# Gated linear attention with adaptive LayerNorm and a quantized FFN

A Trainium2 kernel in raw Bass for eight cores, and a series of changes to it. Each change is traced through the code, then its result is given.

Each core handles one batch element of 2048 tokens, as four tiles of 512 or sixteen groups of 128. Five `Queue` objects hold the instructions of PE, DVE, ACT, POOL and SP; each entry carries tokens (a semaphore and a count) that `emit` turns into waits, and every DMA adds 16 to its slot's semaphore. The first phase normalises x, transposes it into h1 and accumulates the K-V products in PSUM banks 0 and 1. The second phase forms q and u, normalises each head, projects through wo, adds x, normalises again, quantizes and runs the FFN matmul. `fill` writes row_gbb to d_out, and POOL DMAs then add xr and h2 to it.

## The inputs

The reference program's inputs, by name, type and shape, before any split over the cores:

~~~text
L0_attn_x: float32 [8, 2048, 1024]
L0_attn_Wq: float32 [1024, 1024]
L0_attn_Wk: float32 [1024, 1024]
L0_attn_Wv: float32 [1024, 1024]
L0_attn_Wu: float32 [1024, 1024]
L0_attn_Wo: float32 [1024, 1024]
L0_ffn_weight: float32 [1024, 1024]
L0_ffn_bias: float32 [1024]
L0_c: float32 [8, 1024]
L0_wmod: float32 [1024, 6144]
~~~

## The kernel

This version passes the check below.

~~~python
import math
import numpy as np
import concourse.bass as bass
import concourse.mybir as mybir
from concourse.bass_utils import run_bass_kernel_spmd
F32 = mybir.dt.float32
BF16 = mybir.dt.bfloat16
F16 = mybir.dt.float16
AF = mybir.ActivationFunctionType
ALU = mybir.AluOpType
AX = mybir.AxisListType.X
D = 1024
T = 2048
NT = 4
NG = 16
NC = 8
HALF = 1536.0
UP = 1024.0
XR = 5
SR = 3
class Queue:
    def __init__(self, nc, name):
        self.sem = nc.alloc_semaphore("s_" + name)
        self.items = []
        self.n = 0
    def do(self, fn, *after, inc=True):
        self.items.append(([t for t in after if t is not None], fn, self.sem if inc else None, 1))
        if inc:
            self.n += 1
        return (self.sem, self.n)
    def dma(self, slot, out, in_, *after, add=False):
        slot.n += 16
        how = {"accum_op": ALU.add} if add else {}
        self.items.append(([t for t in after if t is not None],
                           lambda e: e.dma_start(out=out, in_=in_, **how), slot.sem, 16))
        return (slot.sem, slot.n)
    def emit(self, eng):
        seen = {}
        for after, fn, sem, step in self.items:
            need = {}
            for s, v in after:
                if v > need.get(s.name, (s, 0))[1]:
                    need[s.name] = (s, v)
            for s, v in need.values():
                if v > seen.get(s.name, 0):
                    eng.wait_ge(s, v)
                    seen[s.name] = v
            if fn is None:
                continue
            ins = fn(eng)
            if sem is not None:
                ins.then_inc(sem, step)
class Slot:
    def __init__(self, nc, name):
        self.sem = nc.alloc_semaphore("d_" + name)
        self.n = 0
def build_nc():
    nc = bass.Bass("TRN2", target_bir_lowering=False,
                   detect_race_conditions=False)
    def dram(name, shape, dt=F32, kind="ExternalInput"):
        return nc.dram_tensor(name, shape, dt, kind=kind)
    d_x = dram("x_tm", [T, D])
    d_w = {w: dram(w, [128, 2, NC, 512]) for w in ("wk", "wv", "wq", "wu")}
    d_wo = dram("wo", [128, NC, D])
    d_fw = dram("ffn_w", [128, NC, D])
    d_fb = dram("ffn_b", [1, D])
    d_c = dram("c_col", [128, NC])
    d_cr = dram("c_row", [1, D])
    d_wa = dram("wmod_a", [128, NC, 2 * D])
    d_wb = dram("wmod_b", [128, 4, NC, D])
    d_idb = dram("ident_bf", [128, 128], BF16)
    d_idh = dram("ident_h", [128, 128], F16)
    d_blk = dram("blocks_bf", [128, 128], BF16)
    d_out = dram("out_tm", [T, D], kind="ExternalOutput")
    BASE, CAP = 17440, 229368
    size = {F32: 4, BF16: 2, F16: 2}
    cur = [BASE]
    def sb(name, shape, dt=F32, at=None):
        nbytes = int(np.prod(shape[1:])) * size[dt]
        off = cur[0] if at is None else at
        if at is None:
            cur[0] = off + ((nbytes + 31) // 32) * 32
        assert off + nbytes <= CAP, f"SBUF overflow: {name} {off + nbytes - CAP}"
        return nc.alloc_sbuf_tensor_at(name, list(shape), dt, offset=off)
    h1_at = cur[0]
    h1 = sb("h1", [128, NT, NC, 512], BF16)
    wk_at = cur[0]
    wk = sb("wk_s", [128, 2, NC, 512], BF16)
    wv_at = cur[0]
    wv = sb("wv_s", [128, 2, NC, 512], BF16)
    wq_at = cur[0]
    wq = sb("wq_s", [128, 2, NC, 512], BF16)
    wu = sb("wu_s", [128, 2, NC, 512], BF16)
    wo = sb("wo_s", [128, NC, D], BF16)
    stage_at = cur[0]
    stage = [sb(f"stage{j}", [128, 2048]) for j in range(SR)]
    accb = sb("accb", [128, D])
    big = sb("big", [128, 512])
    row_g = sb("row_g", [128, D])
    rows_at = cur[0]
    row_cb = sb("row_cb", [128, D])
    row_sb = sb("row_sb", [128, D])
    row_gbb = sb("row_gbb", [128, D])
    xr = [sb(f"xr{j}", [128, D]) for j in range(XR)]
    tmp_at = cur[0]
    xh = [sb(f"xh{j}", [128, D], BF16) for j in range(4)]
    kT = [sb(f"kT{j}", [128, D], BF16) for j in range(4)]
    vT = [sb(f"vT{j}", [128, D], BF16) for j in range(4)]
    tmp_end = cur[0]
    wa = [sb(f"wa{j}", [128, 2048], at=wq_at + 8192 * j) for j in range(NC)]
    silr = sb("silr", [128, D], at=rows_at)
    junk = sb("junk", [128, D], at=rows_at + 4096)
    kT1 = [sb(f"kT1{j}", [128, D], BF16, at=h1_at + 24576 + 2048 * j) for j in range(4)]
    id_b = sb("id_b", [128, 128], BF16)
    id_h = sb("id_h", [128, 128], F16)
    blk = sb("blk", [128, 128], BF16)
    on_f = sb("on_f", [128, 128])
    c_col = sb("c_s", [128, NC])
    silc = sb("silc", [128, NC])
    sa_c = sb("sa_c", [128, NC])
    ca_c = sb("ca_c", [128, NC])
    ca1 = sb("ca1", [128, NC])
    ws_c = sb("ws_c", [128, NC])
    wm_c = sb("wm_c", [128, NC])
    wr_c = sb("wr_c", [128, NC])
    cst = sb("cst", [128, 4])
    halfc, nhalf, mhalf, upc = (cst[:, j:j + 1] for j in range(4))
    bn6 = [sb(f"bn6_{j}", [128, 12]) for j in range(4)]
    mv = [sb(f"mv{j}", [128, 2]) for j in range(4)]
    rt = [sb(f"rt{j}", [128, 1]) for j in range(4)]
    nmr = [sb(f"nmr{j}", [128, 1]) for j in range(4)]
    b6 = [sb(f"b6_{j}", [128, 12]) for j in range(2)]
    m2 = [sb(f"m2_{j}", [128, 2]) for j in range(2)]
    s2 = [sb(f"s2_{j}", [128, 2]) for j in range(2)]
    sq = [sb(f"sq_{j}", [128, 1]) for j in range(2)]
    nm = [sb(f"nm_{j}", [128, 1]) for j in range(2)]
    ve = [sb(f"ve{j}", [128, 1]) for j in range(2)]
    r2 = [sb(f"r2_{j}", [128, 1]) for j in range(2)]
    am = [sb(f"am{j}", [128, 1]) for j in range(2)]
    xs = [sb(f"xs{j}", [128, 1]) for j in range(4)]
    rs = [sb(f"rs{j}", [128, 1]) for j in range(2)]
    kv_bd = sb("kv_bd", [128, NC, 128], BF16)
    fq = sb("fq", [128, NC, D], BF16, at=wk_at)
    q_s = sb("q_s", [128, NC, 512], BF16, at=wv_at)
    u_s = [sb("u_s0", [128, NC, 512], BF16, at=wv_at + 8192),
           sb("u_s1", [128, NC, 512], BF16, at=tmp_at + 8192)]
    wi = [sb(f"wi{j}", [128, D], F16, at=tmp_at + 2048 * j) for j in range(8)]
    xq = [sb(f"xq{j}", [128, D], F16, at=stage_at + 16384 + 2048 * j) for j in range(2)]
    xqT = [sb(f"xqT{j}", [128, NC, 128], BF16, at=stage_at + 20480 + 2048 * j) for j in range(2)]
    osq = [sb(f"osq{j}", [128, 512], BF16, at=tmp_at + 16384 + 1024 * j) for j in range(2)]
    rn = [sb(f"rn{j}", [128, 512], F32, at=tmp_at + 18432 + 2048 * j) for j in range(2)]
    scr = sb("scr", [128, D], BF16, at=tmp_at + 22528)
    assert tmp_at + 24576 <= tmp_end
    h2 = [sb(f"h2_{j}", [128, D], F32, at=stage_at + 4096 * j) for j in range(4)]
    pb = [nc.alloc_psum_tensor(f"pb{i}", [128, 512], F32) for i in range(8)]
    def bank16(i, dt=BF16):
        return pb[i][:].bitcast(dt)
    PE, DVE, ACT, POOL, SP = (Queue(nc, n) for n in ("pe", "dve", "act", "pool", "sp"))
    sl_x = {POOL: [Slot(nc, f"x{j}") for j in range(XR)],
            SP: [Slot(nc, f"xb{j}") for j in range(XR)]}
    sl_f = [Slot(nc, f"fill{j}") for j in range(NT)]
    sl_o = [Slot(nc, f"o{j}") for j in range(XR)]
    sl_y = [Slot(nc, f"y{j}") for j in range(4)]
    sl_s = [Slot(nc, f"st{j}") for j in range(SR)]
    sl_a = [Slot(nc, f"a{j}") for j in range(NC)]
    sl_w = {(w, hf): Slot(nc, f"{w}{hf}") for w in ("wk", "wv", "wq", "wu") for hf in range(2)}
    sl_c = Slot(nc, "const")
    sl_k = Slot(nc, "const2")
    sl_r = Slot(nc, "crow")
    sl_b = Slot(nc, "bias")
    x_tok = {}
    x_free = {}
    def load_x(q, key, g, after):
        s = key % XR
        x_tok[key] = q.dma(sl_x[q][s], xr[s][:],
                           bass.AP(d_x, g * 128 * D, [[D, 128], [1, D]]), *after)
    w_tok = {}
    def load_w(w, dst, hf, *after):
        w_tok[w, hf] = POOL.dma(sl_w[w, hf], dst[:, hf],
                                bass.AP(d_w[w], hf * NC * 512,
                                        [[2 * NC * 512, 128], [512, NC], [1, 512]]), *after)
    st_n = [0]
    st_tok = {}
    st_free = {}
    wa_free = {}
    def load_stage(src, off, row, *after):
        n = st_n[0]
        st_n[0] += 1
        st_tok[n] = SP.dma(sl_s[n % SR], stage[n % SR][:],
                           bass.AP(src, off, [[row, 128], [1, 2048]]),
                           st_free.get(n - SR), wa_free[NC - 1], *after)
        return n
    t_c = SP.dma(sl_c, c_col[:], d_c.ap())
    t_cr = SP.dma(sl_r, silr[:], bass.AP(d_cr, 0, [[0, 128], [1, D]]))
    SP.dma(sl_k, id_b[:], d_idb.ap())
    SP.dma(sl_k, id_h[:], d_idh.ap())
    t_const = SP.dma(sl_k, blk[:], d_blk.ap())
    wa_tok = [SP.dma(sl_a[dc], wa[dc][:],
                     bass.AP(d_wa, dc * 2 * D, [[NC * 2 * D, 128], [1, 2048]])) for dc in range(NC)]
    t_ones = DVE.do(lambda e: e.memset(on_f[:], 1.0))
    t_half = DVE.do(lambda e: e.memset(halfc, HALF))
    t_half = DVE.do(lambda e: e.memset(nhalf, -HALF))
    t_up = DVE.do(lambda e: e.memset(upc, math.log(UP)))
    t_mh = DVE.do(lambda e: e.memset(mhalf, -0.5))
    t_kvz = DVE.do(lambda e: e.memset(kv_bd[:], 0.0))
    t_silr = ACT.do(lambda e: e.activation(out=silr[:], in_=silr[:], func=AF.Silu), t_cr)
    t_silc = ACT.do(lambda e: e.activation(out=silc[:], in_=c_col[:], func=AF.Silu), t_c)
    for g in range(4):
        load_x(POOL, g, g, ())
    load_w("wk", wk, 0, wa_tok[4])
    load_w("wk", wk, 1)
    xh_tok = {}
    tp_tok = {}
    ev_tok = {}
    t_mod_a = [None]
    def xhat(g):
        i, j = divmod(g, 4)
        x = xr[g % XR]
        for hf in range(2):
            t = DVE.do(lambda e, hf=hf: e.bn_stats(
                out=bn6[j][:, 6 * hf:6 * hf + 6], in_=x[:, 512 * hf:512 * hf + 512]), x_tok[g])
        t = DVE.do(lambda e: e.bn_aggr(out=mv[j][:], in_=bn6[j][:]), t)
        t = DVE.do(lambda e: e.tensor_scalar_add(out=rt[j][:], in0=mv[j][:, 1:2], scalar1=1e-5),
                   t, xh_tok.get(g - 4))
        t = DVE.do(lambda e: e.reciprocal(out=rt[j][:], in_=rt[j][:]), t)
        t = ACT.do(lambda e: e.activation(out=rt[j][:], in_=rt[j][:], func=AF.Sqrt), t)
        t = DVE.do(lambda e: e.scalar_tensor_tensor(out=nmr[j][:], in0=mv[j][:, 0:1], scalar=-1.0,
                                                    in1=rt[j][:], op0=ALU.mult, op1=ALU.mult), t)
        xh_tok[g] = x_free[g] = ACT.do(lambda e: e.activation(
            out=xh[j][:], in_=x[:], func=AF.Identity, scale=rt[j][:, 0:1], bias=nmr[j][:, 0:1]),
            t, tp_tok.get((i - 1, 3)))
    def transp(i, c):
        bank = bank16(2 + c % 2)
        for d in range(2):
            dc = 2 * c + d
            for j in range(4):
                tp = PE.do(lambda e, d=d, dc=dc, j=j: e.transpose(
                    out=bank[:, 512 * d + 128 * j:512 * d + 128 * j + 128],
                    in_=xh[j][:, 128 * dc:128 * dc + 128], identity=id_b[:]),
                    xh_tok[4 * i + j], t_const,
                    ev_tok.get((i, 2 * c - 3)) if c >= 2 else ev_tok.get((i - 1, 2 * c + 5)),
                    inc=(d == 1 and j == 3))
        tp_tok[i, c] = tp
        if i == 0:
            t = ACT.do(lambda e: e.copy(
                out=h1[:, i, 2 * c:2 * c + 2],
                in_=bank.rearrange("p (c o) -> p c o", c=2)), tp)
            ev_tok[i, 2 * c] = ev_tok[i, 2 * c + 1] = t
            return
        for d in range(2):
            dc = 2 * c + d
            ev_tok[i, dc] = ACT.do(lambda e, d=d, dc=dc: e.activation(
                out=h1[:, i, dc], in_=bank[:, 512 * d:512 * d + 512], func=AF.Identity,
                scale=ca1[:, dc:dc + 1], bias=sa_c[:, dc:dc + 1]), tp, t_mod_a[0],
                kv_tok.get((1, 3)) if i == 3 else None)
    ring = {"banks": [4, 5, 6], "n": 0, "free": {}}
    def take():
        b = ring["banks"][ring["n"] % len(ring["banks"])]
        ring["n"] += 1
        return b, ring["free"].get(b)
    def mm8(lhs, rhs, bank, *after, each=None):
        for dc in range(NC):
            t = PE.do(lambda e, dc=dc: e.matmul(pb[bank][:], lhs(dc), rhs(dc),
                                                start=(dc == 0), stop=(dc == NC - 1)),
                      *after, each(dc) if each else None, inc=(dc == NC - 1))
        return t
    k_tok, v_tok, kv_tok = {}, {}, {}
    kp_tok, vp_tok = {}, {}
    def kbuf(i, j):
        return kT1[j] if i == 1 else kT[j]
    def kproj(i, hf, j):
        b, free = take()
        t = kp_tok[i] = mm8(lambda dc: h1[:, i, dc, 128 * j:128 * j + 128], lambda dc: wk[:, hf, dc],
                            b, free, w_tok["wk", hf], each=lambda dc: ev_tok[i, dc])
        k_tok[i, j] = ring["free"][b] = ACT.do(lambda e: e.activation(
            out=kbuf(i, j)[:, 512 * hf:512 * hf + 512], in_=pb[b][:], func=AF.Relu, scale=0.125),
            t, kv_tok.get((0 if i == 2 else i - 1, j)) if i != 1 else None)
    def vproj(i, hf, j):
        b, free = take()
        t = vp_tok[i] = mm8(lambda dc: h1[:, i, dc, 128 * j:128 * j + 128], lambda dc: wv[:, hf, dc],
                            b, free, w_tok["wv", hf])
        v_tok[i, j] = ring["free"][b] = ACT.do(lambda e: e.copy(
            out=vT[j][:, 512 * hf:512 * hf + 512], in_=pb[b][:]), t, kv_tok.get((i - 1, j)))
    def kvprod(i, j):
        for p in range(NC):
            t = PE.do(lambda e, p=p: e.matmul(
                pb[p // 4][:, 128 * (p % 4):128 * (p % 4) + 128],
                kbuf(i, j)[:, 128 * p:128 * p + 128], vT[j][:, 128 * p:128 * p + 128],
                start=(i == 0 and j == 0 and p % 4 == 0),
                stop=(i == NT - 1 and j == 3 and p % 4 == 3)),
                k_tok[i, j], v_tok[i, j], inc=(p == NC - 1))
        kv_tok[i, j] = t
    b7 = [None]
    row_tok = {}
    t_acc = [None]
    acc_free = [None]
    big_free = [None]
    fold_tok = [None]
    t_gate = [None]
    def mod_piece(v, c):
        n = load_stage(d_wb, (v * NC + 2 * c) * D, 4 * NC * D, t_gate[0])
        s = stage[n % SR]
        for d in range(2):
            dc = 2 * c + d
            if dc == 0:
                t = DVE.do(lambda e, d=d: e.tensor_scalar(
                    out=accb[:], in0=s[:, 1024 * d:1024 * d + 1024], scalar1=silc[:, 0:1],
                    scalar2=None, op0=ALU.mult), st_tok[n], acc_free[0])
            else:
                t = DVE.do(lambda e, d=d, dc=dc: e.scalar_tensor_tensor(
                    out=accb[:], in0=s[:, 1024 * d:1024 * d + 1024], scalar=silc[:, dc:dc + 1],
                    in1=accb[:], op0=ALU.mult, op1=ALU.add), st_tok[n], t_acc[0])
            t_acc[0] = t
        st_free[n] = t
    def mod_row(v, hf):
        sl = slice(512 * hf, 512 * hf + 512)
        t = PE.do(lambda e: e.matmul(pb[7][:], on_f[:], accb[:, sl], start=True, stop=True),
                  t_acc[0], t_ones, b7[0])
        acc_free[0] = t
        if v == 1:
            t = DVE.do(lambda e: e.tensor_copy(out=row_sb[:, sl], in_=pb[7][:]), t)
        elif v == 2:
            t = DVE.do(lambda e: e.tensor_scalar_add(out=row_cb[:, sl], in0=pb[7][:], scalar1=1.0), t)
        else:
            dst = row_g[:, sl]
            t1 = DVE.do(lambda e: e.tensor_scalar(out=dst, in0=pb[7][:], scalar1=0.0, scalar2=2.0,
                                                  op0=ALU.is_ge, op1=ALU.mult), t, fold_tok[0])
            t2 = DVE.do(lambda e: e.scalar_tensor_tensor(out=big[:], in0=dst, scalar=1.0, in1=pb[7][:],
                                                         op0=ALU.subtract, op1=ALU.mult),
                        t1, big_free[0])
            t1 = DVE.do(lambda e: e.tensor_scalar_max(out=big[:], in0=big[:], scalar1=0.25), t2)
            t = DVE.do(lambda e: e.scalar_tensor_tensor(out=dst, in0=dst, scalar=1.0, in1=big[:],
                                                        op0=ALU.subtract, op1=ALU.mult), t1)
            b7[0] = t2
            row_tok[v, hf] = t
            big_free[0] = t
            return
        b7[0] = t
        row_tok[v, hf] = t
    def wo_piece(c):
        n = load_stage(d_wo, 2 * c * D, NC * D)
        s = stage[n % SR]
        for d in range(2):
            t = DVE.do(lambda e, d=d: e.tensor_tensor(
                out=wo[:, 2 * c + d], in0=s[:, 1024 * d:1024 * d + 1024], in1=row_g[:], op=ALU.mult),
                st_tok[n], row_tok[0, 0], row_tok[0, 1])
        st_free[n] = t
        fold_tok[0] = t
    fw_n, fw_tok, wi_free, fq_tok = {}, {}, {}, {}
    def ffn_quant(ec):
        c, d = divmod(ec, 2)
        if d == 0:
            fw_n[c] = load_stage(d_fw, 2 * c * D, NC * D)
        n = fw_n[c]
        w = stage[n % SR][:, 1024 * d:1024 * d + 1024]
        t = DVE.do(lambda e: e.tensor_reduce(
            out=wm_c[:, ec:ec + 1], in_=w, axis=AX, op=ALU.max, apply_absolute_value=True), st_tok[n])
        t = DVE.do(lambda e: e.tensor_scalar(
            out=ws_c[:, ec:ec + 1], in0=wm_c[:, ec:ec + 1], scalar1=1e-8, scalar2=1.0 / 127.0,
            op0=ALU.max, op1=ALU.mult), t)
        t = DVE.do(lambda e: e.reciprocal(out=wr_c[:, ec:ec + 1], in_=ws_c[:, ec:ec + 1]), t)
        fw_tok[ec] = DVE.do(lambda e: e.tensor_scalar(
            out=wi[ec][:], in0=w, scalar1=wr_c[:, ec:ec + 1], scalar2=HALF,
            op0=ALU.mult, op1=ALU.add), t, tp_tok[NT - 1, 3],
            kv_tok[NT - 1, 3] if ec > 3 else None)
        if d:
            st_free[n] = fw_tok[ec]
    def ffn_transp(ec):
        bank = bank16(7, F16)
        for ic in range(NC):
            tp = PE.do(lambda e, ic=ic: e.transpose(
                out=bank[:, 128 * ic:128 * ic + 128], in_=wi[ec][:, 128 * ic:128 * ic + 128],
                identity=id_h[:]), fw_tok[ec], b7[0], t_const, inc=(ic == NC - 1))
        wi_free[ec] = tp
        b7[0] = fq_tok[ec] = ACT.do(lambda e: e.activation(
            out=fq[:, :, 128 * ec:128 * ec + 128],
            in_=bank.rearrange("p (c o) -> p c o", c=NC), func=AF.Identity, bias=nhalf),
            tp, t_half, kp_tok[NT - 1])
    def wa_sum(dc):
        t = None
        for col, k in ((ca_c, 0), (sa_c, 1)):
            t = DVE.do(lambda e, col=col, k=k: e.scalar_tensor_tensor(
                out=junk[:], in0=wa[dc][:, D * k:D * k + D], scalar=1.0, in1=silr[:],
                op0=ALU.mult, op1=ALU.mult, accum_out=col[:, dc:dc + 1]), wa_tok[dc], t_silr, t,
                wa_free.get(dc - 1))
        wa_free[dc] = t
        t_mod_a[0] = DVE.do(lambda e: e.tensor_scalar_add(
            out=ca1[:, dc:dc + 1], in0=ca_c[:, dc:dc + 1], scalar1=1.0), t)
    def scale(dc):
        ev_tok[0, dc] = DVE.do(lambda e: e.tensor_scalar(
            out=h1[:, 0, dc], in0=h1[:, 0, dc], scalar1=ca1[:, dc:dc + 1], scalar2=sa_c[:, dc:dc + 1],
            op0=ALU.mult, op1=ALU.add), ev_tok[0, dc], t_mod_a[0])
    for dc in range(4):
        wa_sum(dc)
        xhat(dc)
    for c in range(4):
        transp(0, c)
    for dc in range(4, NC):
        wa_sum(dc)
        if dc == 5:
            for d in range(5):
                scale(d)
        if dc > 5:
            scale(dc - 1)
    scale(NC - 1)
    for g in range(4, 9):
        load_x(POOL, g, g, (x_free.get(g - XR),))
    load_w("wv", wv, 0)
    t_gate[0] = w_tok["wv", 0]
    mods = []
    for v in (0, 1, 2, 3):
        for c in range(4):
            mods.append(lambda v=v, c=c: mod_piece(v, c))
        if v == 3:
            mods.append(lambda: None)
        mods.append(lambda v=v: [mod_row(v, hf) for hf in range(2)])
        if v == 0:
            for c in range(4):
                mods.append(lambda c=c: wo_piece(c))
    def more_x(g, *weights):
        load_x(POOL, g, g, (x_free[g - XR],))
        for w, dst, hf in weights:
            load_w(w, dst, hf, wa_free[NC - 1])
    eight = [(hf, j) for hf in range(2) for j in range(4)]
    for n, (hf, j) in enumerate(eight):
        kproj(0, hf, j)
        if n >= 4:
            xhat(n)
    for g in (9, 10):
        more_x(g)
    load_w("wv", wv, 1)
    more_x(11)
    for c in range(4):
        transp(1, c)
    for n, (hf, j) in enumerate(eight):
        kproj(1, hf, j)
    for n, (hf, j) in enumerate(eight):
        vproj(0, hf, j)
        if n < 4:
            xhat(8 + n)
            if n == 0:
                more_x(12, ("wu", wu, 0), ("wu", wu, 1))
        if n >= 5:
            kvprod(0, n - 5)
        if n % 2:
            mods.pop(0)()
    for n, (hf, j) in enumerate(eight):
        vproj(1, hf, j)
        if n == 0:
            kvprod(0, 3)
        if n >= 5:
            kvprod(1, n - 5)
        if n < 4:
            transp(2, n)
        if n % 2:
            mods.pop(0)()
    for n, (hf, j) in enumerate(eight):
        kproj(2, hf, j)
        if n == 0:
            kvprod(1, 3)
        if n < 4:
            if n:
                more_x(12 + n, *([("wq", wq, n - 1)] if n < 3 else []))
            xhat(12 + n)
        if n % 2:
            mods.pop(0)()
    for n, (hf, j) in enumerate(eight):
        vproj(2, hf, j)
        if n >= 5:
            kvprod(2, n - 5)
        if n < 4:
            transp(3, n)
        if n % 2:
            mods.pop(0)()
    for n, (hf, j) in enumerate(eight):
        kproj(3, hf, j)
        if n == 0:
            kvprod(2, 3)
        if n % 2:
            mods.pop(0)()
    fquant = [lambda ec=ec: ffn_quant(ec) for ec in range(NC)]
    for n, (hf, j) in enumerate(eight):
        vproj(3, hf, j)
        if n >= 5:
            kvprod(3, n - 5)
        if mods:
            mods.pop(0)()
    u_tok, q_tok, ou_tok, o_tok = {}, {}, {}, {}
    w_done, f_done = {}, {}
    o_free, s_free = {}, {}
    osq_tok, ln_tok, rn_tok, ot_tok, s_tok = {}, {}, {}, {}, {}
    t_kv = [None]
    x_t, u_bank = {}, {}
    def qproj(i, ec):
        b, free = take()
        t = mm8(lambda dc: wq[:, ec // 4, dc, 128 * (ec % 4):128 * (ec % 4) + 128],
                lambda dc: h1[:, i, dc], b, free, w_tok["wq", ec // 4])
        if i == 0:
            q_tok[i, ec] = ring["free"][b] = DVE.do(lambda e: e.tensor_scalar(
                out=q_s[:, ec], in0=pb[b][:], scalar1=0.0, scalar2=0.125, op0=ALU.max, op1=ALU.mult),
                t, vp_tok[NT - 1])
            return
        q_tok[i, ec] = ring["free"][b] = ACT.do(lambda e: e.activation(
            out=q_s[:, ec], in_=pb[b][:], func=AF.Relu, scale=0.125), t, vp_tok[NT - 1],
            ou_tok.get((i - 1, ec)))
    def uproj(i, ec):
        b, free = take()
        t = mm8(lambda dc: wu[:, ec // 4, dc, 128 * (ec % 4):128 * (ec % 4) + 128],
                lambda dc: h1[:, i, dc], b, free, w_tok["wu", ec // 4])
        u_bank[i, ec] = b, t
    def usilu(i, ec):
        b, t = u_bank[i, ec]
        u_tok[i, ec] = ring["free"][b] = ACT.do(lambda e: e.activation(
            out=u_s[i % 2][:, ec], in_=pb[b][:], func=AF.Silu), t, vp_tok[NT - 1], kv_tok[NT - 1, 3],
            w_done.get(4 * (i - 2) + 3), wi_free[NC - 1] if i else None)
        ou_tok[i, ec] = DVE.do(lambda e: e.tensor_tensor(
            out=u_s[i % 2][:, ec], in0=q_s[:, ec], in1=u_s[i % 2][:, ec], op=ALU.mult),
            ot_tok[8 * i + ec], u_tok[i, ec])
    def ohead(i, p):
        b = p % 2
        n = 8 * i + p
        o_tok[i, p] = PE.do(lambda e: e.matmul(pb[b][:], kv_bd[:, p], q_s[:, p], start=True, stop=True),
                            q_tok[i, p], t_kv[0], o_free.get(b))
        osq_tok[n] = ACT.do(lambda e: e.activation(out=osq[n % 2][:], in_=pb[b][:], func=AF.Square,
                                                   scale=UP),
                            o_tok[i, p], s_tok.get(n - 2), kv_tok[NT - 1, 3])
    def shead(i, p):
        b = p % 2
        n = 8 * i + p
        s_tok[n] = PE.do(lambda e: e.matmul(pb[2][:], blk[:], osq[n % 2][:], start=True, stop=True),
                         osq_tok[n], ln_tok.get(n - 1), t_const, ev_tok[NT - 1, 7])
        ln_tok[n] = t = ACT.do(lambda e: e.activation(
            out=rn[n % 2][:], in_=pb[2][:], func=AF.Ln, scale=1.0 / 64.0),
            s_tok[n], ot_tok.get(n - 2))
        rn_tok[n] = ACT.do(lambda e: e.activation(
            out=rn[n % 2][:], in_=rn[n % 2][:], func=AF.Exp, scale=-0.5, bias=upc), t, t_up)
        ot_tok[n] = o_free[b] = DVE.do(lambda e: e.scalar_tensor_tensor(
            out=q_s[:, p], in0=rn[n % 2][:], scalar=1e12, in1=pb[b][:],
            op0=ALU.min, op1=ALU.mult), rn_tok[n], o_tok[i, p])
    def last_head(i):
        shead(i, 7)
        usilu(i, 0)
    def xunit(i, n):
        if n < 8:
            qproj(i, n)
            if n > 1:
                shead(i, n - 2)
            if n:
                ohead(i, n - 1)
        else:
            uproj(i, n - 8)
            if n == 8:
                shead(i, 6)
                ohead(i, 7)
                if i == 0:
                    last_head(0)
            else:
                usilu(i, n - 8)
    xq_tok, xqT_tok, y_tok, t_tok = {}, {}, {}, {}
    h_tok, hb_tok, r_tok, am_tok, x_p, sq_tok = {}, {}, {}, {}, {}, {}
    acts = {}
    def wproj(g, hf, act=False):
        i, j = divmod(g, 4)
        x = xr[(NG + g) % XR]
        a = g % 2
        acts[g] = act
        b, free = take()
        t = mm8(lambda dc: u_s[i % 2][:, dc, 128 * j:128 * j + 128],
                lambda dc: wo[:, dc, 512 * hf:512 * hf + 512], b, free, ou_tok[i, 7], fold_tok[0])
        w_done[g] = t
        sl = slice(512 * hf, 512 * hf + 512)
        if act:
            x_t[g, hf] = ring["free"][b] = DVE.do(lambda e: e.scalar_tensor_tensor(
                out=x[:, sl], in0=pb[b][:], scalar=1.0, in1=x[:, sl], op0=ALU.mult, op1=ALU.add,
                accum_out=s2[a][:, hf:hf + 1]), t, x_tok[NG + g])
        else:
            x_t[g, hf] = ring["free"][b] = DVE.do(lambda e: e.tensor_tensor(
                out=x[:, sl], in0=pb[b][:], in1=x[:, sl], op=ALU.add), t, x_tok[NG + g])
    def norm1(g):
        x = xr[(NG + g) % XR]
        a = g % 2
        if acts[g]:
            t = DVE.do(lambda e: e.tensor_scalar(
                out=nm[a][:], in0=s2[a][:, 0:1], scalar1=s2[a][:, 1:2], scalar2=-1.0 / D,
                op0=ALU.add, op1=ALU.mult), x_t[g, 0], x_t[g, 1])
            sq_tok[g] = ACT.do(lambda e: e.activation(
                out=scr[:], in_=x[:], func=AF.Square, bias=nm[a][:, 0:1], accum_out=sq[a][:]),
                t, kv_tok[NT - 1, 3])
            tv, var, k = sq_tok[g], sq[a], 1.0 / D
            mean, op = nm[a], ALU.add
        else:
            for hf in range(2):
                t = DVE.do(lambda e, hf=hf: e.bn_stats(out=b6[a][:, 6 * hf:6 * hf + 6],
                                                      in_=x[:, 512 * hf:512 * hf + 512]), x_t[g, hf])
            t = DVE.do(lambda e: e.bn_aggr(out=m2[a][:], in_=b6[a][:]), t)
            tv, var, k = t, m2[a][:, 1:2], 1.0
            mean, op = m2[a], ALU.subtract
        tv = POOL.do(lambda e: e.tensor_scalar(out=ve[a][:], in0=var[:, 0:1], scalar1=k, scalar2=1e-5,
                                               op0=ALU.mult, op1=ALU.add), tv)
        r_tok[g] = POOL.do(lambda e: e.tensor_tensor(out=r2[a][:], in0=ve[a][:], in1=mhalf,
                                                     op=ALU.pow), tv, t_mh, hb_tok.get(g - 2))
        h_tok[g] = DVE.do(lambda e: e.scalar_tensor_tensor(
            out=h2[g % 4][:], in0=x[:], scalar=mean[:, 0:1], in1=row_cb[:], op0=op, op1=ALU.mult),
            row_tok[2, 1], y_out.get(g - 4), t, fw_tok[7])
    def norm2(g):
        a = g % 2
        h = h2[g % 4]
        t = hb_tok[g] = DVE.do(lambda e: e.scalar_tensor_tensor(
            out=h[:], in0=h[:], scalar=r2[a][:, 0:1], in1=row_sb[:],
            op0=ALU.mult, op1=ALU.add), h_tok[g], r_tok[g], row_tok[1, 1])
        t = DVE.do(lambda e: e.tensor_reduce(out=am[a][:], in_=h[:], axis=AX, op=ALU.max,
                                             apply_absolute_value=True), t)
        t = DVE.do(lambda e: e.tensor_scalar(out=xs[g % 4][:], in0=am[a][:], scalar1=1e-8,
                                             scalar2=1.0 / 127.0, op0=ALU.max, op1=ALU.mult),
                   t, y_tok.get(g - 4))
        am_tok[g] = DVE.do(lambda e: e.reciprocal(out=rs[a][:], in_=xs[g % 4][:]),
                           t, xq_tok.get(g - 2))
    def quant(g):
        a = g % 2
        xq_tok[g] = ACT.do(lambda e: e.activation(
            out=xq[a][:], in_=h2[g % 4][:], func=AF.Identity, scale=rs[a][:, 0:1], bias=halfc),
            am_tok[g], t_half, t_tok.get(g - 2), fw_tok[NC - 1])
    def tquant(g):
        a = g % 2
        bank = bank16(7, F16)
        for ic in range(NC):
            tp = PE.do(lambda e, ic=ic: e.transpose(
                out=bank[:, 128 * ic:128 * ic + 128], in_=xq[a][:, 128 * ic:128 * ic + 128],
                identity=id_h[:]), xq_tok[g], b7[0], inc=(ic == NC - 1))
        t_tok[g] = tp
        b7[0] = xqT_tok[g] = ACT.do(lambda e: e.activation(
            out=xqT[a][:], in_=bank.rearrange("p (c o) -> p c o", c=NC), func=AF.Identity,
            bias=nhalf), tp, f_done.get(g - 2), fw_tok[NC - 1])
    def fproj(g, hf):
        key = NG + g
        x = xr[key % XR]
        a = g % 2
        b, free = take()
        sl = slice(512 * hf, 512 * hf + 512)
        t = mm8(lambda ic: xqT[a][:, ic], lambda ic: fq[:, ic, sl], b, free, xqT_tok[g], fq_tok[7])
        f_done[g] = t
        y_tok[g] = ring["free"][b] = DVE.do(lambda e: e.scalar_tensor_tensor(
            out=h2[g % 4][:, sl], in0=pb[b][:], scalar=xs[g % 4][:, 0:1], in1=row_g[:, sl],
            op0=ALU.mult, op1=ALU.mult), t, row_tok["gws"])
        if hf:
            y_out[g] = POOL.dma(sl_y[g % 4], out_rows(g), h2[g % 4][:], y_tok[g], x_out[g], add=True)
    y_out, x_out, fill_tok = {}, {}, {}
    def out_rows(g):
        return bass.AP(d_out, g * 128 * D, [[D, 128], [1, D]])
    def fill():
        for i in range(NT):
            fill_tok[i] = SP.dma(sl_f[i], bass.AP(d_out, i * 512 * D, [[D, 128], [128 * D, 4], [1, D]]),
                                 bass.AP(row_gbb, 0, [[D, 128], [0, 4], [1, D]]), row_tok["gbb"])
    def residual(g):
        key = NG + g
        x_out[g] = POOL.dma(sl_o[key % XR], out_rows(g), xr[key % XR][:], x_t[g, 0], x_t[g, 1],
                            fill_tok[g // 4], add=True)
        if g + XR < NG:
            load_x(SP, key + XR, g + XR, (x_out[g], h_tok[g], sq_tok.get(g)))
    kvprod(NT - 1, 3)
    for b in range(2):
        for s in range(2):
            src = bass.AP(pb[b], 64 * s * 512 + 64 * s, [[512, 64], [128, 4], [1, 64]])
            t_kv[0] = DVE.do(lambda e, b=b, s=s, src=src: e.tensor_copy(
                out=kv_bd[64 * s:64 * s + 64, 4 * b:4 * b + 4, 64 * s:64 * s + 64], in_=src),
                kv_tok[NT - 1, 3], t_kvz)
    o_free[0] = o_free[1] = t_kv[0]
    ring["banks"] = [4, 5, 6, 3]
    ring["n"] = 0
    ring["free"][3] = ev_tok[NT - 1, 7]
    for g in range(XR):
        load_x(SP, NG + g, g, (x_free.get(NG + g - XR),))
    t_bias = SP.dma(sl_b, row_gbb[:], bass.AP(d_fb, 0, [[0, 128], [1, D]]))
    def last_rows():
        row_tok["gbb"] = DVE.do(lambda e: e.tensor_tensor(out=row_gbb[:], in0=row_gbb[:], in1=row_g[:],
                                                          op=ALU.mult), t_bias, row_tok[3, 0], row_tok[3, 1])
        for ec in range(NC):
            t = DVE.do(lambda e, ec=ec: e.tensor_scalar(
                out=accb[:, 128 * ec:128 * ec + 128], in0=id_b[:], scalar1=ws_c[:, ec:ec + 1],
                scalar2=None, op0=ALU.mult), t_const, acc_free[0], fw_tok[ec])
        t_dg[0] = t
    t_dg = [None]
    def last_row():
        t = t_dg[0]
        for hf in range(2):
            sl = slice(512 * hf, 512 * hf + 512)
            tm = PE.do(lambda e, sl=sl: e.matmul(pb[7][:], on_f[:], accb[:, sl], start=True, stop=True),
                       t, b7[0])
            b7[0] = row_tok["gws"] = DVE.do(lambda e, sl=sl: e.tensor_tensor(
                out=row_g[:, sl], in0=pb[7][:], in1=row_g[:, sl], op=ALU.mult), tm, row_tok["gbb"])
    for n in range(16):
        xunit(0, n)
        if mods:
            mods.pop(0)()
        if fquant and n > 5:
            fquant.pop(0)()
        if n > 7:
            ffn_transp(n - 8)
    last_rows()
    fill()
    for g in range(NG):
        i, j = divmod(g, 4)
        act = j >= 2 or i == NT - 1
        X = [lambda n=n: xunit(i + 1, n) for n in range(4 * j, 4 * j + 4)] if i + 1 < NT else []
        if g > 1:
            tquant(g - 2)
        if X:
            X[0]()
        wproj(g, 0, act)
        if X and j == 2:
            last_head(i + 1)
        wproj(g, 1, act)
        norm1(g)
        if X:
            X[1]()
        if g > 1:
            fproj(g - 2, 0)
        norm2(g)
        if X:
            X[2]()
        if g > 1:
            fproj(g - 2, 1)
        quant(g)
        residual(g)
        if X:
            X[3]()
        if g == 0:
            last_row()
    for g in (NG - 2, NG - 1):
        tquant(g)
        fproj(g, 0)
        fproj(g, 1)
    SP.do(None, *[y_out[g] for g in range(NG)], inc=False)
    with nc.Block() as block:
        @block.sync
        def _(eng):
            SP.emit(eng)
        @block.gpsimd
        def _(eng):
            POOL.emit(eng)
        @block.vector
        def _(eng):
            DVE.emit(eng)
        @block.scalar
        def _(eng):
            ACT.emit(eng)
        @block.tensor
        def _(eng):
            PE.emit(eng)
    return nc
def _layout(w):
    return np.ascontiguousarray(w.T.reshape(8, 128, 2, 512).transpose(1, 2, 0, 3))
def kernel(L0_attn_x, L0_attn_Wq, L0_attn_Wk, L0_attn_Wv, L0_attn_Wu,
           L0_attn_Wo, L0_ffn_weight, L0_ffn_bias, L0_c, L0_wmod):
    import ml_dtypes
    bf = ml_dtypes.bfloat16
    x = np.ascontiguousarray(np.asarray(L0_attn_x, dtype=np.float32))
    wmod = np.asarray(L0_wmod, np.float32).reshape(8, 128, 6, 1024)
    shared = {
        "wq": _layout(np.asarray(L0_attn_Wq, np.float32)),
        "wk": _layout(np.asarray(L0_attn_Wk, np.float32)),
        "wv": _layout(np.asarray(L0_attn_Wv, np.float32)),
        "wu": _layout(np.asarray(L0_attn_Wu, np.float32)),
        "wo": np.ascontiguousarray(
            np.asarray(L0_attn_Wo, np.float32).T.reshape(8, 128, 1024).transpose(1, 0, 2)),
        "ffn_w": np.ascontiguousarray(
            np.asarray(L0_ffn_weight, np.float32).reshape(8, 128, 1024).transpose(1, 0, 2)),
        "ffn_b": np.ascontiguousarray(np.asarray(L0_ffn_bias, np.float32).reshape(1, 1024)),
        "wmod_a": np.ascontiguousarray(
            wmod.reshape(1024, 6, 8, 128)[:, [1, 0]].transpose(3, 2, 1, 0)).reshape(128, 8, 2048),
        "wmod_b": np.ascontiguousarray(wmod[:, :, [2, 3, 4, 5]].transpose(1, 2, 0, 3)),
        "ident_bf": np.eye(128).astype(bf),
        "ident_h": np.eye(128).astype(np.float16),
        "blocks_bf": np.kron(np.eye(2), np.ones((64, 64))).astype(bf),
    }
    carr = np.asarray(L0_c, np.float32)
    in_maps = []
    for b in range(8):
        m = dict(shared)
        m["x_tm"] = np.ascontiguousarray(x[b])
        m["c_row"] = np.ascontiguousarray(carr[b:b + 1])
        m["c_col"] = np.ascontiguousarray(carr[b].reshape(8, 128).T)
        in_maps.append(m)
    nc = build_nc()
    res = run_bass_kernel_spmd(nc, in_maps, core_ids=list(range(8)))
    return np.stack([np.asarray(res.results[b]["out_tm"]) for b in range(8)])
~~~

## The check

Each version is built for the chip and then run in the instruction-level simulator with its race detector on. The run must end, and the outputs must be finite and agree with the reference within bounds. A version can fail by a data race (a PSUM bank conflict among them), a semaphore race, a deadlock, NaN or inf, wrong values, a read of memory that it has not written, or a refusal by the build. The simulator fills memory that was never written with NaN and refuses most reads of bytes that still belong to an earlier tile.

## Change 1, to the kernel above

~~~diff
--- before.py
+++ after.py
@@ -161,6 +161,7 @@
     sl_f = [Slot(nc, f"fill{j}") for j in range(NT)]
     sl_o = [Slot(nc, f"o{j}") for j in range(XR)]
     sl_y = [Slot(nc, f"y{j}") for j in range(4)]
+    sl_z = [Slot(nc, f"z{j}") for j in range(2)]
     sl_s = [Slot(nc, f"st{j}") for j in range(SR)]
     sl_a = [Slot(nc, f"a{j}") for j in range(NC)]
     sl_w = {(w, hf): Slot(nc, f"{w}{hf}") for w in ("wk", "wv", "wq", "wu") for hf in range(2)}
@@ -642,11 +643,18 @@
         y_tok[g] = ring["free"][b] = DVE.do(lambda e: e.scalar_tensor_tensor(
             out=h2[g % 4][:, sl], in0=pb[b][:], scalar=xs[g % 4][:, 0:1], in1=row_g[:, sl],
             op0=ALU.mult, op1=ALU.mult), t, row_tok["gws"])
-        if hf:
+        if g == NG - 1:
+            t = DVE.do(lambda e: e.tensor_tensor(out=x[:, sl], in0=x[:, sl], in1=h2[g % 4][:, sl],
+                                                 op=ALU.add), y_tok[g], xg_tok[0])
+            y_out[g, hf] = SP.dma(sl_z[hf], out_half(g, hf), x[:, sl], t, fill_tok[g // 4])
+        elif hf:
             y_out[g] = POOL.dma(sl_y[g % 4], out_rows(g), h2[g % 4][:], y_tok[g], x_out[g], add=True)
     y_out, x_out, fill_tok = {}, {}, {}
+    xg_tok = [None]
     def out_rows(g):
         return bass.AP(d_out, g * 128 * D, [[D, 128], [1, D]])
+    def out_half(g, hf):
+        return bass.AP(d_out, g * 128 * D + 512 * hf, [[D, 128], [1, 512]])
     def fill():
         for i in range(NT):
             fill_tok[i] = SP.dma(sl_f[i], bass.AP(d_out, i * 512 * D, [[D, 128], [128 * D, 4], [1, D]]),
@@ -718,6 +726,8 @@
         norm2(g)
         if X:
             X[2]()
+        if g:
+            tquant(g - 1)
         if g > 1:
             fproj(g - 2, 1)
         quant(g)
@@ -726,11 +736,12 @@
             X[3]()
         if g == 0:
             last_row()
-    for g in (NG - 2, NG - 1):
-        tquant(g)
-        fproj(g, 0)
-        fproj(g, 1)
-    SP.do(None, *[y_out[g] for g in range(NG)], inc=False)
+    for hf in range(2):
+        fproj(NG - 2, hf)
+    tquant(NG - 1)
+    for hf in range(2):
+        fproj(NG - 1, hf)
+    SP.do(None, *y_out.values(), inc=False)
     with nc.Block() as block:
         @block.sync
         def _(eng):
~~~

For the last token tile, this change has fproj add h2 into the xr buffer and store each half to d_out from SP, and it places tquant(g - 1) inside the main loop. Two things are to be checked: whether the last tile's rows in d_out receive residual, row_gbb and h2 exactly once with residual's DMA ordered against fproj, and whether every tquant call leaves xqT right for its fproj.

`residual(15)` still issues its accumulating POOL DMA, with key = 31, so it reads xr[1] on sl_o[1]. That slot serves g = 0, 5, 10 and 15, and this fourth DMA takes it from 48 to 64. In fproj(15) the new DVE add writes `out=x[:, sl]`, the same xr[1], after `y_tok[g], xg_tok[0]`. `xg_tok = [None]` is never assigned again, and `Queue.do` drops None. The chain behind y_tok[15] runs through the matmul, xqT, xq and the norms back to x_t; it contains 48 on sl_o[1], from the reload of xr[1], but never x_out[15]. DVE can overwrite xr[1] while the DMA reads it.

A second fault comes later, since SP's store waits for that add: it is a plain write, so the filled row_gbb is lost, and it is unordered against the accumulating DMA.

`tquant(g - 2)` stays and `tquant(g - 1)` joins it, so tiles 0 to 13 are transposed twice. xq is rewritten only after the second t_tok, and fproj waits for the second xqT_tok, so xqT is right.

Verdict: it fails with a data race.

Result: the version failed with a data race.

~~~text
RaceCondition: Single-core race (core 0)
WRITE(xr1_59) without proper synchronization with prior op READ(xr1_59) that updates d_o1 to 64, but this WRITE only waited on d_o1 >= 48. The prior op is SDMA packets on SWDGE queue 0 (qPoolDynamic) engines 0,1,2,3,4,5,6,7,8,9,10,11,12,13,14,15 (#53 on engine 0).
Prior Instruction I-458 :  PL DMACopy out=[dt.float32@out_tm_set+1966080:[[1024, 128], [1, 1024]]] in=[dt.float32@xr1_59_set:[[1024, 128], [1, 1024]]] queue=qPoolDynamic mode=Copy oob_is_err=True cce_op=AluOpType.add single_packet=False ant_dge_precooked=False  update:S[d_o1]+=16
Current Instruction I-1463 : DVE TensorTensor out=[dt.float32@xr1_59_set:[[1024, 128], [1, 512]]] in=[dt.float32@xr1_59_set:[[1024, 128], [1, 512]], dt.float32@h2_3_165_set:[[1024, 128], [1, 512]]] op=AluOpType.add  update:S[s_dve]++1
~~~

## Change 2, to the kernel above

~~~diff
--- before.py
+++ after.py
@@ -249,6 +249,11 @@
             return
         for d in range(2):
             dc = 2 * c + d
+            if i == 1 and c % 2:
+                ev_tok[i, dc] = DVE.do(lambda e, d=d, dc=dc: e.tensor_scalar(
+                    out=h1[:, i, dc], in0=bank[:, 512 * d:512 * d + 512], scalar1=ca1[:, dc:dc + 1],
+                    scalar2=sa_c[:, dc:dc + 1], op0=ALU.mult, op1=ALU.add), tp, t_mod_a[0])
+                continue
             ev_tok[i, dc] = ACT.do(lambda e, d=d, dc=dc: e.activation(
                 out=h1[:, i, dc], in_=bank[:, 512 * d:512 * d + 512], func=AF.Identity,
                 scale=ca1[:, dc:dc + 1], bias=sa_c[:, dc:dc + 1]), tp, t_mod_a[0],
@@ -264,6 +269,7 @@
                                                 start=(dc == 0), stop=(dc == NC - 1)),
                       *after, each(dc) if each else None, inc=(dc == NC - 1))
         return t
+    b7 = [None]
     k_tok, v_tok, kv_tok = {}, {}, {}
     kp_tok, vp_tok = {}, {}
     def kbuf(i, j):
~~~

This change moves the scaled evacuation of tile 1's odd transpose pairs in transp from ACT to DVE, and adds an earlier b7 assignment. Two things are to be checked: whether every later transpose into the bank waits, through ev_tok, for all DVE reads of it, and whether kproj and vproj of tile 1 read h1 only after the engine that writes each slice has finished.

transp puts pair c in bank 2 + c % 2. With `if i == 1 and c % 2`, both halves of pairs 1 and 3 (bank 3) go to DVE, while pairs 0 and 2 (bank 2) stay on ACT. Later transposes into bank 3 wait for ev_tok[1, 3] (pair 3) and ev_tok[1, 7] (tile 2, pair 1), each the d = 1 half of the pair before. Each half increments s_dve once, and the Trainium skill's PSUM page gives VectorE a strict FIFO queue, so that count includes d = 0. Tile 1's own pair 1 waits for ev_tok[0, 7], the `scale` token that follows ACT's copy, so ACT's earlier read of bank 3 is over before DVE's first.

kproj passes `each=lambda dc: ev_tok[i, dc]`, so PE waits for ACT's counts at dc = 0, 1, 4, 5 and for DVE's at 2, 3, 6, 7. vproj carries no `each`, but it follows kproj(1, ...) in the PE queue, behind those waits. `t_mod_a[0]` is wa_sum(7)'s token, so ca1 and sa_c are complete. The earlier `b7 = [None]` is assigned again before any use.

Verdict: it passes the check.

Result: the version passed the check.

## Change 3, on top of change 2

~~~diff
--- before.py
+++ after.py
@@ -249,7 +249,7 @@
             return
         for d in range(2):
             dc = 2 * c + d
-            if i == 1 and c % 2:
+            if i == 1 and d:
                 ev_tok[i, dc] = DVE.do(lambda e, d=d, dc=dc: e.tensor_scalar(
                     out=h1[:, i, dc], in0=bank[:, 512 * d:512 * d + 512], scalar1=ca1[:, dc:dc + 1],
                     scalar2=sa_c[:, dc:dc + 1], op0=ALU.mult, op1=ALU.add), tp, t_mod_a[0])
~~~

This change splits tile 1's evacuation in transp by half of each bank, so that ACT copies d = 0 and DVE copies d = 1 of every pair. Two things are to be checked: whether ACT and DVE are kept from accessing one PSUM bank at the same time, and whether the next transposes into a bank wait for the reads of both its halves.

`bank16(2 + c % 2)` holds a whole pair in one 2048-byte bank: d = 0 in bytes 0 to 1023, d = 1 in bytes 1024 to 2047. With `if i == 1 and d`, ACT reads the first half and DVE the second, each over 128 partitions. Both wait for `tp` and `t_mod_a[0]`, the latter an older DVE token. For pair 0, tp releases both engines at once, and neither waits for the other's token. The Trainium skill's PSUM page says that reads by two engines on one bank and quadrant collide even at disjoint columns. ACT and DVE can therefore be in pb[2] together, and on a chip such reads mostly get wrong data.

Pair 2's transposes wait for ev_tok[1, 1], and pair 3's for ev_tok[1, 3]. In the version it starts from, one engine evacuated both halves of a pair; here those odd entries are DVE tokens alone, so PE can overwrite bank 2 under ACT's read of dc = 0. This second fault needs pair 0's DVE half to have finished, whereas the two reads already conflict when pair 0's tp arrives.

Verdict: it fails with a data race.

Result: the version failed with a data race.

~~~text
PsumBankConflict: PSUM bank conflict (core 0): DVE READ(pb2) and the earlier Activation READ(pb2) both use PSUM bank 2, partitions 0-31, and nothing orders them: the earlier instruction is Activation instruction #31 and engine DVE is only synchronized with Activation instructions through #30. Two engines may not access one 2048-byte PSUM bank within the same 32-partition quadrant at the same time, reads included and whether or not their bytes overlap (here partitions 0-127 on Activation and 0-127 on DVE): the bank is one single-ported RAM per partition and the hardware does not arbitrate. On trn2 the NEFF runs to completion and NRT reports TRAINIUM_NC_ERROR_TYPE_PSUM_COLLISION (NRT_EXEC_COMPLETED_WITH_ERR, code 1004), a colliding read can return corrupted data and a colliding Activation or DVE write is mostly dropped; measured for every pairing of a PE write, an Activation read or write and a DVE read or write in one block, clean across quadrants and across banks. Order the two with a semaphore wait, or put them on different banks. (neuron-cc's scheduler fences such pairs, in a pass concourse does not run; Tile serializes the accesses to each PSUM bank.)
[cut]
~~~

## Change 4, to the kernel above

~~~diff
--- before.py
+++ after.py
@@ -552,8 +552,10 @@
             if n == 8:
                 shead(i, 6)
                 ohead(i, 7)
-                if i == 0:
-                    last_head(0)
+            elif n == 9:
+                shead(i, 7)
+                usilu(i, 0)
+                usilu(i, 1)
             else:
                 usilu(i, n - 8)
     xq_tok, xqT_tok, y_tok, t_tok = {}, {}, {}, {}
@@ -601,7 +603,7 @@
                                                      op=ALU.pow), tv, t_mh, hb_tok.get(g - 2))
         h_tok[g] = DVE.do(lambda e: e.scalar_tensor_tensor(
             out=h2[g % 4][:], in0=x[:], scalar=mean[:, 0:1], in1=row_cb[:], op0=op, op1=ALU.mult),
-            row_tok[2, 1], y_out.get(g - 4), t, fw_tok[7])
+            row_tok[2, 1], y_tok.get(g - 4), t, fw_tok[7])
     def norm2(g):
         a = g % 2
         h = h2[g % 4]
@@ -617,9 +619,12 @@
                            t, xq_tok.get(g - 2))
     def quant(g):
         a = g % 2
+        x = xr[(NG + g) % XR]
         xq_tok[g] = ACT.do(lambda e: e.activation(
             out=xq[a][:], in_=h2[g % 4][:], func=AF.Identity, scale=rs[a][:, 0:1], bias=halfc),
-            am_tok[g], t_half, t_tok.get(g - 2), fw_tok[NC - 1])
+            am_tok[g], t_half, t_tok.get(g - 2), wi_free[NC - 1])
+        x_p[g] = POOL.do(lambda e: e.tensor_tensor(out=x[:], in0=x[:], in1=row_gbb[:], op=ALU.add),
+                         h_tok[g], sq_tok.get(g), row_tok["gbb"])
     def tquant(g):
         a = g % 2
         bank = bank16(7, F16)
~~~

This change runs the last head in xunit's n == 9 step, changes the waits of h_tok and xq_tok, and has POOL add row_gbb to xr in quant. Two things are to be checked: whether h2[g % 4] is rewritten only after the output DMA has read it, and whether row_gbb reaches each d_out row exactly once, with residual's DMA ordered against the POOL add.

`h_tok[g]` rewrites h2[g % 4] after `y_tok.get(g - 4)`, the DVE product that fproj left there. The POOL DMA y_out[g - 4] reads that buffer after the same token, and y_out's one remaining waiter is SP's closing `SP.do`. From g = 4, DVE can rewrite h2[0] while tile 0's DMA still reads it.

An earlier break is at iteration 0, in xr[16 % 5] = xr[1]. quant(0) queues a POOL add that writes all of xr[1] and stores its token in x_p[0], which nothing reads. residual(0) then queues a POOL DMA that reads xr[1] after `x_t[g, 0], x_t[g, 1],` and fill_tok[0], tokens of DVE and SP. Standing behind the add on POOL is no order: the Trainium skill's GPSIMD page says that completion gates only what waits on the instruction's semaphore. The DMA can read xr[1] before the add has written it.

`fill` also still writes row_gbb to every d_out row, so the add through xr delivers it twice. That third fault shows only in the values, after the unordered read.

Verdict: it fails with a data race.

Result: the version failed with a data race.

~~~text
RaceCondition: Single-core race (core 0)
READ(xr1_59) without proper synchronization with prior op WRITE(xr1_59) which is Pool instruction #31, but this READ is only synchronized with Pool instructions through #29. The current op is SDMA packets on SWDGE queue 0 (qPoolDynamic) engines 0,1,2,3,4,5,6,7,8,9,10,11,12,13,14,15 (#24 on engine 0).
Prior Instruction I-331 :  PL TensorTensor out=[dt.float32@xr1_59_set:[[1024, 128], [1, 1024]]] in=[dt.float32@xr1_59_set:[[1024, 128], [1, 1024]], dt.float32@row_gbb_57_set:[[1024, 128], [1, 1024]]] op=AluOpType.add  update:S[s_pool]++1
[cut]
~~~
